# A change to a kernel

A Trainium2 kernel in raw Bass for eight cores. Each change is traced through the code before it is run; then its result is given, and at the end why.

## The inputs

The reference program's inputs, by name, type and shape, before any split over the cores:

~~~text
dense_ctx: float32 [2048, 16]
ids: int32 [2048, 32]
tbl_0: float32 [12500, 256]
tbl_1: float32 [1000, 256]
tbl_2: float32 [1250, 256]
tbl_3: float32 [12500, 256]
tbl_4: float32 [1250, 256]
tbl_5: float32 [1250, 256]
tbl_6: float32 [1000, 256]
tbl_7: float32 [12500, 256]
tbl_8: float32 [12500, 256]
tbl_9: float32 [1250, 256]
tbl_10: float32 [1250, 256]
tbl_11: float32 [1250, 256]
tbl_12: float32 [1250, 256]
tbl_13: float32 [1250, 256]
tbl_14: float32 [1250, 256]
tbl_15: float32 [1250, 256]
tbl_16: float32 [1250, 256]
tbl_17: float32 [12500, 256]
tbl_18: float32 [1000, 256]
tbl_19: float32 [1250, 256]
tbl_20: float32 [12500, 256]
tbl_21: float32 [12500, 256]
tbl_22: float32 [1250, 256]
tbl_23: float32 [1000, 256]
tbl_24: float32 [1000, 256]
tbl_25: float32 [1000, 256]
tbl_26: float32 [1250, 256]
tbl_27: float32 [1250, 256]
tbl_28: float32 [1000, 256]
tbl_29: float32 [1250, 256]
tbl_30: float32 [1250, 256]
tbl_31: float32 [1000, 256]
W_top1: float32 [512, 512]
b_top1: float32 [512]
W_top2: float32 [512, 256]
b_top2: float32 [256]
W_top3: float32 [256, 1]
~~~

## The kernel

This version passes the check below.

~~~python
from contextlib import ExitStack
import concourse.bass as bass
from concourse import mybir
P = 128
F32 = mybir.dt.float32
F32R = mybir.dt.float32r
I32 = mybir.dt.int32
U32 = mybir.dt.uint32
ALU = mybir.AluOpType
ACT = mybir.ActivationFunctionType
CORES = 8
N_FEAT = 32
DEPTH = 256
HALVES = DEPTH // P
N_DENSE = 16
TILES = 2
ROWS = TILES * P
LOOKED = (1, 6, 18, 23, 24)
N_LOOK = len(LOOKED)
GATHERED = tuple(f for f in range(N_FEAT) if f not in LOOKED)
F = len(GATHERED)
SLOTS = GATHERED + LOOKED
ROW_TILES = 8
CHUNKS = 2 * N_LOOK
CHUNK_TILES = ROW_TILES // 2
GATHERS = ROWS * F // P
UNITS = GATHERS // 2
UNIT = 2 * P
LAST_UNIT = UNITS - 1
assert UNITS * UNIT == ROWS * F
X_RING = 28
PACE = 200
STAGE_RING = 3
PART_RING = 5
ONEHOT_RING = 4
IDS_FIRST = 2
QUAD = P // N_FEAT
Q = P // QUAD
QUADS = TILES * Q
GROUP = 4
GROUPS = QUADS // GROUP
TILE_GROUPS = Q // GROUP
K_TILES = 4
B = 8
BLOCKS = ((8, 0), (16, 0), (24, 0), (24, 16))
SQUARES = (8, 24)
EARLY_BLOCKS, LATE_BLOCKS = (1, 2), (0, 3)
T_COLUMNS = (slice(16, 24), slice(24, 32), slice(0, 16))
T_PIECES = len(T_COLUMNS)
WARM_FIRST, WARM_LAST = 28, 8
LOOK_AT = {n: (2 * n, 2 * n + 1) for n in range(N_LOOK)}
DOTS_FROM = N_LOOK - 1
QUADS_A_STEP = 5
def quads_until(step):
    if step < DOTS_FROM:
        return 0
    whole = UNIT * min(step, UNITS) // F // QUAD
    return whole if step >= UNITS else min(whole, QUADS_A_STEP * (step - DOTS_FROM + 1))
def groups_until(step):
    return quads_until(step) // GROUP
FIRST_DONE = next(step for step in range(UNITS) if quads_until(step) >= Q)
STAGES = (None, None, "turn", "layer1a", "layer1b", "layer2", "layer3")
FIRST_TILE_AT = {FIRST_DONE + k: what for k, what in enumerate(STAGES)}
LAYER1_PARTS = {"layer1a": (0, 1), "layer1b": (2, 3)}
def by_dve(u):
    if u <= DOTS_FROM:
        return u in (DOTS_FROM - 2, DOTS_FROM)
    if FIRST_DONE < u <= FIRST_DONE + 2:
        return False
    return u % 2 == 0 and u != LAST_UNIT
def copied_by_dve(u):
    return sum(by_dve(v) or v == LAST_UNIT for v in range(u))
def copied_by_act(u):
    return sum(not by_dve(v) for v in range(u))
def unit_spans(u):
    spans, at = [], 0
    while at < UNIT:
        row, slot = divmod(UNIT * u + at, F)
        left = UNIT - at
        if slot or left < F:
            piece = (at, row, 1, slot, min(F - slot, left))
        else:
            piece = (at, row, left // F, 0, F)
        spans.append(piece)
        at += piece[2] * piece[4]
    return spans
def row_places():
    return [(q // Q, Q * j + q % Q) for q in range(QUADS) for j in range(QUAD)]
def operand_rows():
    def row(a, b):
        i, m = sorted((SLOTS[a], SLOTS[b]))
        return i * (2 * N_FEAT - i - 1) // 2 + (m - i - 1)
    n_pairs = N_FEAT * (N_FEAT - 1) // 2
    rows = []
    for m0, i0 in BLOCKS:
        for m in range(m0, m0 + B):
            for i in range(i0, i0 + 2 * B):
                if m == i:
                    rows.append(n_pairs + B * SQUARES.index(m0) + m - m0)
                elif m0 <= i < m:
                    rows.append(row(i - B, m - B))
                else:
                    rows.append(row(i, m))
    assert sorted(rows) == list(range(n_pairs + N_DENSE))
    return rows
def build(nc, ids, ids_looked, joined, tables, dense, w1, b1, w2, b2, w3, y):
    H1, H2 = w1.shape[2], w2.shape[2]
    M1, M2 = H1 // P, H2 // P
    TABLE_P = tables[0].shape[0]
    TABLE_SPLIT = TABLE_P // 16 * 16
    with ExitStack() as ctx:
        def sb(name, shape, dt=F32):
            return ctx.enter_context(nc.sbuf_tensor(name, shape, dt))
        def ps(name, shape):
            return ctx.enter_context(nc.psum_tensor(name, shape, F32))
        def sem(name):
            return ctx.enter_context(nc.semaphore(name))
        ids_sb = sb("ids_sb", [P, 2, GATHERS], I32)
        rows_sb = sb("rows_sb", [P, GATHERS], U32)
        X = sb("X", [P, X_RING, DEPTH])
        pace = sb("pace", [P, PACE])
        XT = sb("XT", [P, HALVES, ROWS, N_FEAT])
        ids_all = sb("ids_all", [P, N_LOOK, ROWS], I32)
        row_of = sb("row_of", [P, ROW_TILES])
        stage = [sb(f"stage{k}", [P, ROW_TILES, DEPTH]) for k in range(STAGE_RING)]
        def chunk_of(q):
            n, c = divmod(q, 2)
            return stage[n % STAGE_RING][0:TABLE_P, CHUNK_TILES * c:CHUNK_TILES * (c + 1), :]
        part_hi = [sb(f"part_hi{k}", [P, CHUNK_TILES, DEPTH], F32R) for k in range(PART_RING)]
        part_lo = [sb(f"part_lo{k}", [P, CHUNK_TILES, DEPTH], F32R) for k in range(PART_RING)]
        onehot = [sb(f"onehot{k}", [P, CHUNK_TILES, ROWS], F32R) for k in range(ONEHOT_RING)]
        Z = sb("Z", [P, N_FEAT, Q])
        T = sb("T", [P, 2, N_FEAT, N_FEAT // 2])
        TT = sb("TT", [P, K_TILES, P])
        h1 = sb("h1", [P, M1, P])
        h2 = sb("h2", [P, M2, P])
        y_sb = sb("y_sb", [1, TILES, P])
        dense_sb = sb("dense_sb", [P, TILES, N_DENSE])
        w1_sb = sb("w1_sb", [P, K_TILES, H1])
        w2_sb = sb("w2_sb", [P, M1, H2])
        w3_sb = sb("w3_sb", [P, M2])
        b1_sb = sb("b1_sb", [P, M1])
        b2_sb = sb("b2_sb", [P, M2])
        ident = sb("ident", [P, P])
        below = sb("below", [P, B, B])
        xt_ps = [ps(f"xt_ps{k}", [P, HALVES, UNIT]) for k in range(2)]
        dots_ps = [ps(f"dots_ps{k}", [P, GROUP, P]) for k in range(2)]
        def turned_rows(u, h):
            return xt_ps[h][:, 0, :] if u == LAST_UNIT else xt_ps[u % 2][:, h, :]
        banks = [ps(f"bank{k}", [P, 4, P]) for k in range(4)]
        look_ps = [[banks[2 * k + h][:, 0:2, :].rearrange("p a b -> p (a b)") for h in range(HALVES)] for k in range(2)]
        turn_banks = [banks[0:3], [xt_ps[0][:, :, :].rearrange("p h (k b) -> p (h k) b", b=P),
                                   dots_ps[0],
                                   xt_ps[1][:, :, :].rearrange("p h (k b) -> p (h k) b", b=P)]]
        TURNED_AT = {EARLY_BLOCKS[0]: (0, 0), EARLY_BLOCKS[1]: (1, 0), LATE_BLOCKS[0]: (2, 0), LATE_BLOCKS[1]: (2, 1)}
        H2_BANK = (0, 1)
        Y_BANK = 2
        WARM_BANK = 3
        ids_landed = sem("ids_landed")
        ids_all_landed = sem("ids_all_landed")
        ids_rest_landed = sem("ids_rest_landed")
        table_landed = [sem(f"table_landed{n}") for n in range(N_LOOK)]
        dense_landed = sem("dense_landed")
        w1_landed = sem("w1_landed")
        w2_landed = sem("w2_landed")
        small_landed = sem("small_landed")
        gathered = [sem(f"gathered{g}") for g in range(GATHERS)]
        paced = sem("paced")
        rows_ready = sem("rows_ready")
        row_of_ready = sem("row_of_ready")
        hi_ready = sem("hi_ready")
        lo_ready = sem("lo_ready")
        onehot_ready = sem("onehot_ready")
        looked_up = sem("looked_up")
        looked_stored = sem("looked_stored")
        ident_zeroed = sem("ident_zeroed")
        ident_ready = sem("ident_ready")
        below_ready = sem("below_ready")
        turned = sem("turned")
        xt_by_dve = sem("xt_by_dve")
        xt_by_act = sem("xt_by_act")
        dots_done = sem("dots_done")
        z_by_dve = sem("z_by_dve")
        z_by_act = sem("z_by_act")
        z_turned = sem("z_turned")
        squares_set = sem("squares_set")
        t_ready = sem("t_ready")
        c_turned = sem("c_turned")
        tt_by_dve = sem("tt_by_dve")
        tt_by_act = sem("tt_by_act")
        h1_summed = sem("h1_summed")
        h1_by_act = sem("h1_by_act")
        h1_by_dve = sem("h1_by_dve")
        h2_summed = sem("h2_summed")
        h2_by_act = sem("h2_by_act")
        h2_by_dve = sem("h2_by_dve")
        y_summed = sem("y_summed")
        y_ready = sem("y_ready")
        y_stored = sem("y_stored")
        block = ctx.enter_context(nc.Block())
        @block.sync
        def _(sp):
            def load_table(n):
                if n >= STAGE_RING:
                    sp.wait_ge(lo_ready, 2 * (n - STAGE_RING + 1))
                for rows in (slice(0, TABLE_SPLIT), slice(TABLE_SPLIT, TABLE_P)):
                    sp.dma_start(stage[n % STAGE_RING][rows, :, :], tables[n][rows, :, :]).then_inc(table_landed[n], 16)
            sp.dma_start(ids_sb[:, :, :], ids).then_inc(ids_landed, 16)
            def load_ids(n, end):
                sp.dma_start(ids_all[:, n:end, :],
                             ids_looked[:, n:end, :].broadcast_to([P, end - n, ROWS])).then_inc(ids_rest_landed if n else ids_all_landed, 16)
            load_ids(0, IDS_FIRST)
            load_table(0)
            load_ids(IDS_FIRST, N_LOOK)
            for n in range(1, N_LOOK):
                load_table(n)
            sp.dma_start(dense_sb[:, :, :], dense).then_inc(dense_landed, 16)
            sp.dma_start(w1_sb[:, :, :], w1).then_inc(w1_landed, 16)
            sp.dma_start(w2_sb[:, :, :], w2).then_inc(w2_landed, 16)
            sp.dma_start(b1_sb[:, :], b1).then_inc(small_landed, 16)
            sp.dma_start(b2_sb[:, :], b2).then_inc(small_landed, 16)
            sp.dma_start(w3_sb[:, :], w3).then_inc(small_landed, 16)
            sp.wait_ge(y_ready, TILES)
            sp.dma_start(y, y_sb[:, :, :].rearrange("o t b -> o (t b)")).then_inc(y_stored, 16)
            sp.wait_ge(y_stored, 16)
        @block.gpsimd
        def _(pool):
            pool.iota(row_of[:, :], pattern=[[1, ROW_TILES]], base=0, channel_multiplier=ROW_TILES,
                      allow_small_or_imprecise_dtypes=True).then_inc(row_of_ready, 1)
            pool.memset(ident[:, :], 0.0).then_inc(ident_zeroed, 1)
            pool.wait_ge(ident_zeroed, 1)
            pool.affine_select(out=ident[:, :], in_=ident[:, :], compare_op=ALU.not_equal, fill=1.0,
                               base=0, pattern=[[-1, P]], channel_multiplier=1).then_inc(ident_ready, 1)
            pool.memset(below[:, :, :], 1.0).then_inc(below_ready, 1)
            pool.wait_ge(below_ready, 1)
            pool.affine_select(out=below[:, :, :], in_=below[:, :, :], compare_op=ALU.is_gt, fill=0.0, base=0,
                               pattern=[[1, B], [-1, B]], channel_multiplier=0).then_inc(below_ready, 1)
            pool.wait_ge(rows_ready, 1)
            for g in range(GATHERS):
                if g > 0:
                    if g >= X_RING and g % 2 == 0:
                        pool.wait_ge(turned, (g - X_RING) // 2 + 1)
                    pool.memset(pace[:, :], 0.0).then_inc(paced, 1)
                    pool.wait_ge(paced, g)
                pool.indirect_dma_start(
                    X[:, g % X_RING, :], None, joined, bass.IndirectOffsetOnAxis(rows_sb[:, g:g + 1], 0)
                ).then_inc(gathered[g], 16)
        @block.tensor
        def _(pe):
            def wait_copied(u):
                if copied_by_dve(u):
                    pe.wait_ge(xt_by_dve, copied_by_dve(u))
                if copied_by_act(u):
                    pe.wait_ge(xt_by_act, copied_by_act(u))
            def turn_unit(u):
                if u >= 2:
                    wait_copied(u if u == LAST_UNIT else u - 1)
                for e in range(2):
                    g = 2 * u + e
                    pe.wait_ge(gathered[g], 16)
                    for h in range(HALVES):
                        last = pe.transpose(turned_rows(u, h)[:, e * P:(e + 1) * P], X[:, g % X_RING, h * P:(h + 1) * P],
                                            ident[:, :])
                last.then_inc(turned, 1)
            def keep_warm(turns):
                for _ in range(turns):
                    pe.transpose(banks[WARM_BANK][:, 0, :], ident[:, :], ident[:, :])
            def look_up(q):
                n, c = divmod(q, 2)
                pe.wait_ge(onehot_ready, q + 1)
                for part, ready in ((part_hi, hi_ready), (part_lo, lo_ready)):
                    pe.wait_ge(ready, q + 1)
                    for h in range(HALVES):
                        if c == 0 and n > 1 and part is part_hi:
                            pe.wait_ge(looked_stored, HALVES * (n - 2) + h + 1)
                        for r in range(CHUNK_TILES):
                            last = pe.matmul(look_ps[n % 2][h], part[q % PART_RING][0:TABLE_P, r, h * P:(h + 1) * P],
                                             onehot[q % ONEHOT_RING][0:TABLE_P, r, :],
                                             start=c == 0 and part is part_hi and r == 0,
                                             stop=c == 1 and part is part_lo and r == CHUNK_TILES - 1)
                        if part is part_lo:
                            last.then_inc(looked_up, 1)
            def dots(first, end):
                for q in range(first, end):
                    g, place = divmod(q, GROUP)
                    if q == 0:
                        pe.wait_ge(looked_stored, HALVES * N_LOOK)
                    if g >= 2 and place == 0:
                        pe.wait_ge(z_by_dve, g - 1)
                        pe.wait_ge(z_by_act, g - 1)
                    for h in range(HALVES):
                        rows = XT[:, h, QUAD * q:QUAD * (q + 1), :].rearrange("p b f -> p (b f)")
                        last = pe.matmul(dots_ps[g % 2][:, place, :], rows, rows,
                                         start=(h == 0), stop=(h == HALVES - 1))
                    if place == GROUP - 1:
                        last.then_inc(dots_done, 1)
            def turn_c(t, blocks):
                if t > 0:
                    pe.wait_ge(y_ready, t)
                for k in blocks:
                    bank, place = TURNED_AT[k]
                    m0, i0 = BLOCKS[k]
                    if k in EARLY_BLOCKS:
                        pe.wait_ge(z_turned, T_PIECES * t + EARLY_BLOCKS.index(k) + 1)
                    else:
                        pe.wait_ge(t_ready, t + 1)
                    pe.transpose(turn_banks[t][bank][:, place, :], T[:, i0 // (2 * B), m0:m0 + B, :].rearrange("p m i -> p (m i)"),
                                 ident[:, :]).then_inc(c_turned, 1)
            def layer1(t, m, blocks):
                for k in blocks:
                    if k in EARLY_BLOCKS:
                        pe.wait_ge(tt_by_act, len(EARLY_BLOCKS) * t + EARLY_BLOCKS.index(k) + 1)
                    else:
                        pe.wait_ge(tt_by_dve, t + 1)
                    last = pe.matmul(banks[m][:, m, :], w1_sb[:, k, m * P:(m + 1) * P], TT[:, k, :],
                                     start=(k == EARLY_BLOCKS[0]), stop=(k == LATE_BLOCKS[-1]))
                if LATE_BLOCKS[-1] in blocks:
                    last.then_inc(h1_summed, 1)
            def layer2(t):
                for k in range(M1):
                    if k == 0:
                        pe.wait_ge(h1_by_dve, M1 // 2 * t + 1)
                    pe.wait_ge((h1_by_act, h1_by_dve)[k % 2], M1 // 2 * t + k // 2 + 1)
                    for m in range(M2):
                        last = pe.matmul(banks[H2_BANK[m]][:, m, :], w2_sb[:, k, m * P:(m + 1) * P], h1[:, k, :],
                                         start=(k == 0), stop=(k == M1 - 1))
                        if k == M1 - 1:
                            last.then_inc(h2_summed, 1)
            def layer3(t):
                for k in range(M2):
                    pe.wait_ge((h2_by_act, h2_by_dve)[k], t + 1)
                    last = pe.matmul(banks[Y_BANK][0:1, 3, :], w3_sb[:, k:k + 1], h2[:, k, :],
                                     start=(k == 0), stop=(k == M2 - 1))
                last.then_inc(y_summed, 1)
            pe.wait_ge(ident_ready, 1)
            keep_warm(WARM_FIRST)
            for step in range(UNITS):
                for q in LOOK_AT.get(step, ()):
                    look_up(q)
                turn_unit(step)
                if quads_until(step) > quads_until(step - 1):
                    wait_copied(step)
                    dots(quads_until(step - 1), quads_until(step))
                what = FIRST_TILE_AT.get(step)
                if what == "turn":
                    turn_c(0, EARLY_BLOCKS + LATE_BLOCKS)
                if what == "layer1a":
                    pe.wait_ge(w1_landed, 16)
                    pe.wait_ge(w2_landed, 16)
                    pe.wait_ge(small_landed, 48)
                for m in LAYER1_PARTS.get(what, ()):
                    layer1(0, m, EARLY_BLOCKS + LATE_BLOCKS)
                if what == "layer2":
                    layer2(0)
                if what == "layer3":
                    layer3(0)
            wait_copied(UNITS)
            dots(quads_until(UNITS - 1), QUADS)
            keep_warm(WARM_LAST)
            turn_c(TILES - 1, EARLY_BLOCKS)
            for k in EARLY_BLOCKS:
                for m in range(M1):
                    layer1(TILES - 1, m, (k,))
                    if k == EARLY_BLOCKS[1] and m == 0:
                        turn_c(TILES - 1, LATE_BLOCKS)
            for m in range(M1):
                layer1(TILES - 1, m, LATE_BLOCKS)
            layer2(TILES - 1)
            layer3(TILES - 1)
        def copy_turned(engine_copy, u):
            for at, row, rows, slot, slots in unit_spans(u):
                done = engine_copy(XT[:, :, row:row + rows, slot:slot + slots],
                                   xt_ps[u % 2][:, :, at:at + rows * slots].rearrange("p h (b f) -> p h b f", f=slots))
            return done
        def copy_last_turned(engine_copy, h):
            for at, row, rows, slot, slots in unit_spans(LAST_UNIT):
                done = engine_copy(XT[:, h, row:row + rows, slot:slot + slots],
                                   turned_rows(LAST_UNIT, h)[:, at:at + rows * slots].rearrange("p (b f) -> p b f", f=slots))
            return done
        def copy_dots(engine_copy, g, samples):
            first = GROUP * g % Q
            for j in samples:
                own = slice(N_FEAT * j, N_FEAT * (j + 1))
                done = engine_copy(Z[own, :, first:first + GROUP].rearrange("p m q -> p q m"), dots_ps[g % 2][own, :, own])
            return done
        @block.vector
        def _(dve):
            def make_lo(q):
                dve.wait_ge(hi_ready, q + 1)
                dve.tensor_tensor(part_lo[q % PART_RING][0:TABLE_P], chunk_of(q),
                                  part_hi[q % PART_RING][0:TABLE_P].bitcast(F32), ALU.subtract).then_inc(lo_ready, 1)
            def make_onehot(q):
                n, c = divmod(q, 2)
                if n == IDS_FIRST and c == 0:
                    dve.wait_ge(ids_rest_landed, 16)
                if q >= ONEHOT_RING:
                    dve.wait_ge(looked_up, HALVES * (q - ONEHOT_RING + 1))
                rows = row_of[0:TABLE_P, CHUNK_TILES * c:CHUNK_TILES * (c + 1)].rearrange("p (r o) -> p r o", o=1)
                each = ids_all[0:TABLE_P, n:n + 1, :]
                shape = [TABLE_P, CHUNK_TILES, ROWS]
                dve.tensor_tensor(onehot[q % ONEHOT_RING][0:TABLE_P, :, :], each.broadcast_to(shape), rows.broadcast_to(shape),
                                  ALU.is_equal).then_inc(onehot_ready, 1)
            def group_dots(g):
                dve.wait_ge(dots_done, g + 1)
                copy_dots(dve.tensor_copy, g, range(0, QUAD // 2)).then_inc(z_by_dve, 1)
            def turn_z(t):
                dve.wait_ge(z_by_dve, TILE_GROUPS * (t + 1))
                dve.wait_ge(z_by_act, TILE_GROUPS * (t + 1))
                if t > 0:
                    dve.wait_ge(c_turned, K_TILES * t)
                for columns in T_COLUMNS:
                    dve.transpose(T[:, :, columns, :].rearrange("p c m i -> p m c i"), Z[:, columns, :]).then_inc(z_turned, 1)
                if t == 0:
                    dve.wait_ge(below_ready, 2)
                    dve.wait_ge(dense_landed, 16)
                dve.wait_ge(z_turned, T_PIECES * (t + 1))
                def square(m):
                    return T[:, m // (2 * B), m:m + B, m % (2 * B):m % (2 * B) + B]
                for m in SQUARES:
                    done = dve.copy_predicated(square(m), below[:, :, :].bitcast(U32), square(m - B))
                done.then_inc(squares_set, 1)
                dve.wait_ge(squares_set, t + 1)
                for s, m in enumerate(SQUARES):
                    half = T[:, m // (2 * B), :, :].rearrange("p m i -> p (m i)")
                    at = m * 2 * B + m % (2 * B)
                    diagonal = half[:, at:at + (B - 1) * (2 * B + 1) + 1:2 * B + 1]
                    done = dve.tensor_copy(diagonal, dense_sb[:, t, B * s:B * s + B])
                done.then_inc(t_ready, 1)
            def operand(t):
                dve.wait_ge(c_turned, K_TILES * (t + 1))
                dve.tensor_copy(TT[:, 0:K_TILES:3, :], turn_banks[t][2][:, 0:2, :]).then_inc(tt_by_dve, 1)
            def relu1(t, m):
                dve.wait_ge(h1_summed, M1 * t + m + 1)
                dve.tensor_scalar(h1[:, m, :], banks[m][:, m, :], b1_sb[:, m:m + 1], 0.0,
                                  ALU.add, ALU.max).then_inc(h1_by_dve, 1)
            def relu2(t):
                m = 1
                dve.wait_ge(h2_summed, M2 * t + m + 1)
                dve.tensor_scalar(h2[:, m, :], banks[H2_BANK[m]][:, m, :], b2_sb[:, m:m + 1], 0.0,
                                  ALU.add, ALU.max).then_inc(h2_by_dve, 1)
            dve.wait_ge(ids_landed, 16)
            dve.tensor_tensor(rows_sb[:, :], ids_sb[:, 0, :], ids_sb[:, 1, :], ALU.add).then_inc(rows_ready, 1)
            dve.wait_ge(row_of_ready, 1)
            dve.wait_ge(ids_all_landed, 16)
            make_onehot(0)
            make_onehot(1)
            make_lo(0)
            make_lo(1)
            for q in range(2, ONEHOT_RING):
                make_onehot(q)
                make_lo(q)
            for step in range(UNITS):
                if by_dve(step):
                    dve.wait_ge(turned, step + 1)
                    copy_turned(dve.tensor_copy, step).then_inc(xt_by_dve, 1)
                if step == LAST_UNIT:
                    dve.wait_ge(turned, step + 1)
                    copy_last_turned(dve.tensor_copy, 0).then_inc(xt_by_dve, 1)
                for q in LOOK_AT.get(step, ()):
                    if q + ONEHOT_RING < CHUNKS:
                        make_onehot(q + ONEHOT_RING)
                        make_lo(q + ONEHOT_RING)
                for g in range(groups_until(step - 1), groups_until(step)):
                    group_dots(g)
                    if g == TILE_GROUPS - 1:
                        turn_z(0)
                what = FIRST_TILE_AT.get(step)
                if what == "turn":
                    operand(0)
                if what == "layer1a":
                    dve.wait_ge(small_landed, 48)
                for m in LAYER1_PARTS.get(what, ()):
                    if m % 2 == 1:
                        relu1(0, m)
                if what == "layer2":
                    relu2(0)
            for g in range(groups_until(UNITS - 1), GROUPS):
                group_dots(g)
            turn_z(TILES - 1)
            operand(TILES - 1)
            for m in range(1, M1, 2):
                relu1(TILES - 1, m)
            relu2(TILES - 1)
        @block.scalar
        def _(act):
            def copy(dst, src):
                return act.activation(dst, src, ACT.Copy)
            def make_hi(q):
                act.wait_ge(table_landed[q // 2], 32)
                if q >= PART_RING:
                    act.wait_ge(looked_up, HALVES * (q - PART_RING + 1))
                copy(part_hi[q % PART_RING][0:TABLE_P], chunk_of(q)).then_inc(hi_ready, 1)
            def store_looked(n):
                for h in range(HALVES):
                    act.wait_ge(looked_up, HALVES * (2 * n + 1) + h + 1)
                    copy(XT[:, h, :, F + n], look_ps[n % 2][h]).then_inc(looked_stored, 1)
            def group_dots(g):
                act.wait_ge(dots_done, g + 1)
                if g == TILE_GROUPS:
                    act.wait_ge(z_turned, T_PIECES)
                copy_dots(copy, g, range(QUAD // 2, QUAD)).then_inc(z_by_act, 1)
            def operand(t):
                for e, k in enumerate(EARLY_BLOCKS):
                    act.wait_ge(c_turned, K_TILES * t + e + 1)
                    copy(TT[:, k, :], turn_banks[t][e][:, 0, :]).then_inc(tt_by_act, 1)
            def relu1(t, m):
                act.wait_ge(h1_summed, M1 * t + m + 1)
                act.activation(h1[:, m, :], banks[m][:, m, :], ACT.Relu,
                               bias=b1_sb[:, m:m + 1]).then_inc(h1_by_act, 1)
            def relu2(t):
                m = 0
                act.wait_ge(h2_summed, M2 * t + m + 1)
                act.activation(h2[:, m, :], banks[H2_BANK[m]][:, m, :], ACT.Relu,
                               bias=b2_sb[:, m:m + 1]).then_inc(h2_by_act, 1)
            def out(t):
                act.wait_ge(y_summed, t + 1)
                copy(y_sb[:, t, :], banks[Y_BANK][0:1, 3, :]).then_inc(y_ready, 1)
            for q in range(ONEHOT_RING):
                make_hi(q)
            for step in range(UNITS):
                for q in LOOK_AT.get(step, ()):
                    if q % 2 == 1:
                        store_looked(q // 2)
                if step == LAST_UNIT:
                    act.wait_ge(turned, step + 1)
                    copy_last_turned(copy, 1).then_inc(xt_by_act, 1)
                elif not by_dve(step):
                    act.wait_ge(turned, step + 1)
                    copy_turned(copy, step).then_inc(xt_by_act, 1)
                for q in LOOK_AT.get(step, ()):
                    if q + ONEHOT_RING < CHUNKS:
                        make_hi(q + ONEHOT_RING)
                for g in range(groups_until(step - 1), groups_until(step)):
                    group_dots(g)
                what = FIRST_TILE_AT.get(step)
                if what == "turn":
                    operand(0)
                if what == "layer1a":
                    act.wait_ge(small_landed, 48)
                for m in LAYER1_PARTS.get(what, ()):
                    if m % 2 == 0:
                        relu1(0, m)
                if what == "layer2":
                    relu2(0)
                if what == "layer3":
                    out(0)
            for g in range(groups_until(UNITS - 1), GROUPS):
                group_dots(g)
            operand(TILES - 1)
            for m in range(0, M1, 2):
                relu1(TILES - 1, m)
            relu2(TILES - 1)
            out(TILES - 1)
def kernel(**inputs):
    import numpy as np
    import concourse.bacc as bacc
    from concourse.bass_utils import run_bass_kernel_spmd
    nc = bacc.Bacc("TRN2", target_bir_lowering=False, num_devices=1)
    per_core = [{} for _ in range(CORES)]
    def given(name, parts):
        parts = [np.ascontiguousarray(a) for a in parts]
        for arrays, a in zip(per_core, parts):
            arrays[name] = a
        return nc.dram_tensor(name, parts[0].shape, mybir.dt.from_np(parts[0].dtype), kind="ExternalInput").ap()
    def same(name, a):
        return given(name, [np.ascontiguousarray(a)] * CORES)
    joined = [np.asarray(inputs[f"tbl_{f}"]) for f in GATHERED]
    before = np.cumsum([0] + [t.shape[0] for t in joined[:-1]]).astype(np.int32)
    def pairs(a):
        return a.reshape(GATHERS, P).T
    ids_in = np.asarray(inputs["ids"])
    assert ids_in.shape[0] == CORES * ROWS
    ids = ids_in[:, list(GATHERED)].reshape(CORES, ROWS, F)
    before = pairs(np.broadcast_to(before, (ROWS, F)))
    ids = given("ids", [np.stack([pairs(ids[c]), before], axis=1) for c in range(CORES)])
    ids_looked = given("ids_looked", list(ids_in[:, list(LOOKED)].reshape(CORES, ROWS, N_LOOK).transpose(0, 2, 1)[:, None]))
    joined = same("joined", np.concatenate(joined, axis=0))
    tables = [np.asarray(inputs[f"tbl_{f}"]) for f in LOOKED]
    tables = [same(f"tbl_{f}", t.reshape(-1, ROW_TILES, DEPTH)) for f, t in zip(LOOKED, tables)]
    tile, lane = np.array(row_places()).T
    dense_in = np.asarray(inputs["dense_ctx"]).reshape(CORES, ROWS, N_DENSE)
    dense = np.empty((CORES, P, TILES, N_DENSE), dense_in.dtype)
    dense[:, lane, tile] = dense_in
    dense = given("dense_ctx", list(dense))
    def by_partition(w):
        return w.reshape(-1, P, w.shape[1]).transpose(1, 0, 2)
    w1 = same("w1", by_partition(np.asarray(inputs["W_top1"])[operand_rows()]))
    b1 = same("b1", np.asarray(inputs["b_top1"]).reshape(-1, P).T)
    w2 = same("w2", by_partition(np.asarray(inputs["W_top2"])))
    b2 = same("b2", np.asarray(inputs["b_top2"]).reshape(-1, P).T)
    w3 = same("w3", np.asarray(inputs["W_top3"]).reshape(-1, P).T)
    y = nc.dram_tensor("y", (1, ROWS), F32, kind="ExternalOutput").ap()
    build(nc, ids, ids_looked, joined, tables, dense, w1, b1, w2, b2, w3, y)
    result = run_bass_kernel_spmd(nc, per_core, core_ids=list(range(CORES)))
    y = np.stack([r["y"][0] for r in result.results])
    return y[:, tile * P + lane].reshape(-1, 1)
~~~

## The check

Each version is built for the chip and then run in the instruction-level simulator with its race detector on. The run must end, and the outputs must be finite and agree with the reference within bounds. A version can fail by a data race, a semaphore race, a deadlock, NaN or inf, wrong values, a read of memory that it has not written, or a refusal by the build. The simulator fills memory that was never written with NaN and refuses most reads of bytes that still belong to an earlier tile.

## Change 1, to the kernel above

~~~diff
--- before.py
+++ after.py
@@ -13,8 +13,7 @@
 DEPTH = 256
 HALVES = DEPTH // P
 N_DENSE = 16
-TILES = 2
-ROWS = TILES * P
+ROWS = 2 * P
 LOOKED = (1, 6, 18, 23, 24)
 N_LOOK = len(LOOKED)
 GATHERED = tuple(f for f in range(N_FEAT) if f not in LOOKED)
@@ -29,17 +28,27 @@
 LAST_UNIT = UNITS - 1
 assert UNITS * UNIT == ROWS * F
 X_RING = 28
-PACE = 200
+PACE = 320
 STAGE_RING = 3
 PART_RING = 5
 ONEHOT_RING = 4
 IDS_FIRST = 2
 QUAD = P // N_FEAT
 Q = P // QUAD
-QUADS = TILES * Q
+QUADS = ROWS // QUAD
+TILE_QUADS = (Q, Q // 2, Q // 2)
+TILES = len(TILE_QUADS)
+TILE_END = tuple(sum(TILE_QUADS[:t + 1]) for t in range(TILES))
 GROUP = 4
 GROUPS = QUADS // GROUP
-TILE_GROUPS = Q // GROUP
+GROUPS_END = tuple(end // GROUP for end in TILE_END)
+assert TILE_END[-1] == QUADS
+def tile_of(q):
+    return next(t for t in range(TILES) if q < TILE_END[t])
+def first_of(t):
+    return TILE_END[t] - TILE_QUADS[t]
+def columns_of(t):
+    return QUAD * TILE_QUADS[t]
 K_TILES = 4
 B = 8
 BLOCKS = ((8, 0), (16, 0), (24, 0), (24, 16))
@@ -58,15 +67,17 @@
     return whole if step >= UNITS else min(whole, QUADS_A_STEP * (step - DOTS_FROM + 1))
 def groups_until(step):
     return quads_until(step) // GROUP
-FIRST_DONE = next(step for step in range(UNITS) if quads_until(step) >= Q)
-STAGES = (None, None, "turn", "layer1a", "layer1b", "layer2", "layer3")
-FIRST_TILE_AT = {FIRST_DONE + k: what for k, what in enumerate(STAGES)}
+DONE_AT = tuple(next(step for step in range(UNITS) if quads_until(step) >= TILE_END[t]) for t in range(TILES - 1))
+STAGES = ((None, None, "turn", "layer1a", "layer1b", "layer2", "layer3"),
+          (None, "turn", "layer1a", "layer1b", "layer2", "layer3"))
+TILE_AT = {DONE_AT[t] + k: (t, what) for t in range(TILES - 1) for k, what in enumerate(STAGES[t])}
+assert len(TILE_AT) == sum(len(stages) for stages in STAGES) and max(TILE_AT) < UNITS
 LAYER1_PARTS = {"layer1a": (0, 1), "layer1b": (2, 3)}
 def by_dve(u):
     if u <= DOTS_FROM:
         return u in (DOTS_FROM - 2, DOTS_FROM)
-    if FIRST_DONE < u <= FIRST_DONE + 2:
-        return False
+    if any(done < u <= done + 2 for done in DONE_AT):
+        return u == LAST_UNIT - 1
     return u % 2 == 0 and u != LAST_UNIT
 def copied_by_dve(u):
     return sum(by_dve(v) or v == LAST_UNIT for v in range(u))
@@ -85,7 +96,9 @@
         at += piece[2] * piece[4]
     return spans
 def row_places():
-    return [(q // Q, Q * j + q % Q) for q in range(QUADS) for j in range(QUAD)]
+    return [(tile_of(q), Q * j + q - first_of(tile_of(q))) for q in range(QUADS) for j in range(QUAD)]
+def y_index():
+    return [QUAD * first_of(t) + lane // Q * TILE_QUADS[t] + lane % Q for t, lane in row_places()]
 def operand_rows():
     def row(a, b):
         i, m = sorted((SLOTS[a], SLOTS[b]))
@@ -129,12 +142,14 @@
         part_hi = [sb(f"part_hi{k}", [P, CHUNK_TILES, DEPTH], F32R) for k in range(PART_RING)]
         part_lo = [sb(f"part_lo{k}", [P, CHUNK_TILES, DEPTH], F32R) for k in range(PART_RING)]
         onehot = [sb(f"onehot{k}", [P, CHUNK_TILES, ROWS], F32R) for k in range(ONEHOT_RING)]
-        Z = sb("Z", [P, N_FEAT, Q])
+        Z_first = sb("Z_first", [P, N_FEAT, Q])
+        Z_late = stage[STAGE_RING - 1][:, 0:N_FEAT * Q // DEPTH, :].rearrange("p r (m q) -> p (r m) q", q=Q)
+        Z = (Z_first, Z_first, Z_late)
         T = sb("T", [P, 2, N_FEAT, N_FEAT // 2])
         TT = sb("TT", [P, K_TILES, P])
         h1 = sb("h1", [P, M1, P])
         h2 = sb("h2", [P, M2, P])
-        y_sb = sb("y_sb", [1, TILES, P])
+        y_sb = sb("y_sb", [1, ROWS])
         dense_sb = sb("dense_sb", [P, TILES, N_DENSE])
         w1_sb = sb("w1_sb", [P, K_TILES, H1])
         w2_sb = sb("w2_sb", [P, M1, H2])
@@ -149,7 +164,7 @@
             return xt_ps[h][:, 0, :] if u == LAST_UNIT else xt_ps[u % 2][:, h, :]
         banks = [ps(f"bank{k}", [P, 4, P]) for k in range(4)]
         look_ps = [[banks[2 * k + h][:, 0:2, :].rearrange("p a b -> p (a b)") for h in range(HALVES)] for k in range(2)]
-        turn_banks = [banks[0:3], [xt_ps[0][:, :, :].rearrange("p h (k b) -> p (h k) b", b=P),
+        turn_banks = [banks[0:3], banks[0:3], [xt_ps[0][:, :, :].rearrange("p h (k b) -> p (h k) b", b=P),
                                    dots_ps[0],
                                    xt_ps[1][:, :, :].rearrange("p h (k b) -> p (h k) b", b=P)]]
         TURNED_AT = {EARLY_BLOCKS[0]: (0, 0), EARLY_BLOCKS[1]: (1, 0), LATE_BLOCKS[0]: (2, 0), LATE_BLOCKS[1]: (2, 1)}
@@ -221,7 +236,7 @@
             sp.dma_start(b2_sb[:, :], b2).then_inc(small_landed, 16)
             sp.dma_start(w3_sb[:, :], w3).then_inc(small_landed, 16)
             sp.wait_ge(y_ready, TILES)
-            sp.dma_start(y, y_sb[:, :, :].rearrange("o t b -> o (t b)")).then_inc(y_stored, 16)
+            sp.dma_start(y, y_sb[:, :]).then_inc(y_stored, 16)
             sp.wait_ge(y_stored, 16)
         @block.gpsimd
         def _(pool):
@@ -312,7 +327,7 @@
                         pe.wait_ge(tt_by_act, len(EARLY_BLOCKS) * t + EARLY_BLOCKS.index(k) + 1)
                     else:
                         pe.wait_ge(tt_by_dve, t + 1)
-                    last = pe.matmul(banks[m][:, m, :], w1_sb[:, k, m * P:(m + 1) * P], TT[:, k, :],
+                    last = pe.matmul(banks[m][:, m, 0:columns_of(t)], w1_sb[:, k, m * P:(m + 1) * P], TT[:, k, 0:columns_of(t)],
                                      start=(k == EARLY_BLOCKS[0]), stop=(k == LATE_BLOCKS[-1]))
                 if LATE_BLOCKS[-1] in blocks:
                     last.then_inc(h1_summed, 1)
@@ -322,14 +337,15 @@
                         pe.wait_ge(h1_by_dve, M1 // 2 * t + 1)
                     pe.wait_ge((h1_by_act, h1_by_dve)[k % 2], M1 // 2 * t + k // 2 + 1)
                     for m in range(M2):
-                        last = pe.matmul(banks[H2_BANK[m]][:, m, :], w2_sb[:, k, m * P:(m + 1) * P], h1[:, k, :],
+                        last = pe.matmul(banks[H2_BANK[m]][:, m, 0:columns_of(t)], w2_sb[:, k, m * P:(m + 1) * P],
+                                         h1[:, k, 0:columns_of(t)],
                                          start=(k == 0), stop=(k == M1 - 1))
                         if k == M1 - 1:
                             last.then_inc(h2_summed, 1)
             def layer3(t):
                 for k in range(M2):
                     pe.wait_ge((h2_by_act, h2_by_dve)[k], t + 1)
-                    last = pe.matmul(banks[Y_BANK][0:1, 3, :], w3_sb[:, k:k + 1], h2[:, k, :],
+                    last = pe.matmul(banks[Y_BANK][0:1, 3, 0:columns_of(t)], w3_sb[:, k:k + 1], h2[:, k, 0:columns_of(t)],
                                      start=(k == 0), stop=(k == M2 - 1))
                 last.then_inc(y_summed, 1)
             pe.wait_ge(ident_ready, 1)
@@ -337,23 +353,25 @@
             for step in range(UNITS):
                 for q in LOOK_AT.get(step, ()):
                     look_up(q)
-                turn_unit(step)
+                if step != LAST_UNIT:
+                    turn_unit(step)
                 if quads_until(step) > quads_until(step - 1):
                     wait_copied(step)
                     dots(quads_until(step - 1), quads_until(step))
-                what = FIRST_TILE_AT.get(step)
+                t, what = TILE_AT.get(step, (0, None))
                 if what == "turn":
-                    turn_c(0, EARLY_BLOCKS + LATE_BLOCKS)
-                if what == "layer1a":
+                    turn_c(t, EARLY_BLOCKS + LATE_BLOCKS)
+                if what == "layer1a" and t == 0:
                     pe.wait_ge(w1_landed, 16)
                     pe.wait_ge(w2_landed, 16)
                     pe.wait_ge(small_landed, 48)
                 for m in LAYER1_PARTS.get(what, ()):
-                    layer1(0, m, EARLY_BLOCKS + LATE_BLOCKS)
+                    layer1(t, m, EARLY_BLOCKS + LATE_BLOCKS)
                 if what == "layer2":
-                    layer2(0)
+                    layer2(t)
                 if what == "layer3":
-                    layer3(0)
+                    layer3(t)
+            turn_unit(LAST_UNIT)
             wait_copied(UNITS)
             dots(quads_until(UNITS - 1), QUADS)
             keep_warm(WARM_LAST)
@@ -378,11 +396,15 @@
                                    turned_rows(LAST_UNIT, h)[:, at:at + rows * slots].rearrange("p (b f) -> p b f", f=slots))
             return done
         def copy_dots(engine_copy, g, samples):
-            first = GROUP * g % Q
+            t = tile_of(GROUP * g)
+            first = GROUP * g - first_of(t)
             for j in samples:
                 own = slice(N_FEAT * j, N_FEAT * (j + 1))
-                done = engine_copy(Z[own, :, first:first + GROUP].rearrange("p m q -> p q m"), dots_ps[g % 2][own, :, own])
+                done = engine_copy(Z[t][own, :, first:first + GROUP].rearrange("p m q -> p q m"), dots_ps[g % 2][own, :, own])
             return done
+        def lanes_of(t, ap, packed=False):
+            step = TILE_QUADS[t] if packed else Q
+            return ap.rearrange("p k (j q) -> p k j q", q=step)[:, :, :, 0:TILE_QUADS[t]]
         @block.vector
         def _(dve):
             def make_lo(q):
@@ -404,12 +426,12 @@
                 dve.wait_ge(dots_done, g + 1)
                 copy_dots(dve.tensor_copy, g, range(0, QUAD // 2)).then_inc(z_by_dve, 1)
             def turn_z(t):
-                dve.wait_ge(z_by_dve, TILE_GROUPS * (t + 1))
-                dve.wait_ge(z_by_act, TILE_GROUPS * (t + 1))
+                dve.wait_ge(z_by_dve, GROUPS_END[t])
+                dve.wait_ge(z_by_act, GROUPS_END[t])
                 if t > 0:
                     dve.wait_ge(c_turned, K_TILES * t)
                 for columns in T_COLUMNS:
-                    dve.transpose(T[:, :, columns, :].rearrange("p c m i -> p m c i"), Z[:, columns, :]).then_inc(z_turned, 1)
+                    dve.transpose(T[:, :, columns, :].rearrange("p c m i -> p m c i"), Z[t][:, columns, :]).then_inc(z_turned, 1)
                 if t == 0:
                     dve.wait_ge(below_ready, 2)
                     dve.wait_ge(dense_landed, 16)
@@ -428,15 +450,16 @@
                 done.then_inc(t_ready, 1)
             def operand(t):
                 dve.wait_ge(c_turned, K_TILES * (t + 1))
-                dve.tensor_copy(TT[:, 0:K_TILES:3, :], turn_banks[t][2][:, 0:2, :]).then_inc(tt_by_dve, 1)
+                dve.tensor_copy(lanes_of(t, TT[:, 0:K_TILES:3, 0:columns_of(t)], packed=True),
+                                lanes_of(t, turn_banks[t][2][:, 0:2, :])).then_inc(tt_by_dve, 1)
             def relu1(t, m):
                 dve.wait_ge(h1_summed, M1 * t + m + 1)
-                dve.tensor_scalar(h1[:, m, :], banks[m][:, m, :], b1_sb[:, m:m + 1], 0.0,
+                dve.tensor_scalar(h1[:, m, 0:columns_of(t)], banks[m][:, m, 0:columns_of(t)], b1_sb[:, m:m + 1], 0.0,
                                   ALU.add, ALU.max).then_inc(h1_by_dve, 1)
             def relu2(t):
                 m = 1
                 dve.wait_ge(h2_summed, M2 * t + m + 1)
-                dve.tensor_scalar(h2[:, m, :], banks[H2_BANK[m]][:, m, :], b2_sb[:, m:m + 1], 0.0,
+                dve.tensor_scalar(h2[:, m, 0:columns_of(t)], banks[H2_BANK[m]][:, m, 0:columns_of(t)], b2_sb[:, m:m + 1], 0.0,
                                   ALU.add, ALU.max).then_inc(h2_by_dve, 1)
             dve.wait_ge(ids_landed, 16)
             dve.tensor_tensor(rows_sb[:, :], ids_sb[:, 0, :], ids_sb[:, 1, :], ALU.add).then_inc(rows_ready, 1)
@@ -453,27 +476,26 @@
                 if by_dve(step):
                     dve.wait_ge(turned, step + 1)
                     copy_turned(dve.tensor_copy, step).then_inc(xt_by_dve, 1)
-                if step == LAST_UNIT:
-                    dve.wait_ge(turned, step + 1)
-                    copy_last_turned(dve.tensor_copy, 0).then_inc(xt_by_dve, 1)
                 for q in LOOK_AT.get(step, ()):
                     if q + ONEHOT_RING < CHUNKS:
                         make_onehot(q + ONEHOT_RING)
                         make_lo(q + ONEHOT_RING)
                 for g in range(groups_until(step - 1), groups_until(step)):
                     group_dots(g)
-                    if g == TILE_GROUPS - 1:
-                        turn_z(0)
-                what = FIRST_TILE_AT.get(step)
+                    if g + 1 in GROUPS_END:
+                        turn_z(GROUPS_END.index(g + 1))
+                t, what = TILE_AT.get(step, (0, None))
                 if what == "turn":
-                    operand(0)
-                if what == "layer1a":
+                    operand(t)
+                if what == "layer1a" and t == 0:
                     dve.wait_ge(small_landed, 48)
                 for m in LAYER1_PARTS.get(what, ()):
                     if m % 2 == 1:
-                        relu1(0, m)
+                        relu1(t, m)
                 if what == "layer2":
-                    relu2(0)
+                    relu2(t)
+            dve.wait_ge(turned, UNITS)
+            copy_last_turned(dve.tensor_copy, 0).then_inc(xt_by_dve, 1)
             for g in range(groups_until(UNITS - 1), GROUPS):
                 group_dots(g)
             turn_z(TILES - 1)
@@ -496,35 +518,33 @@
                     copy(XT[:, h, :, F + n], look_ps[n % 2][h]).then_inc(looked_stored, 1)
             def group_dots(g):
                 act.wait_ge(dots_done, g + 1)
-                if g == TILE_GROUPS:
+                if g == GROUPS_END[0]:
                     act.wait_ge(z_turned, T_PIECES)
                 copy_dots(copy, g, range(QUAD // 2, QUAD)).then_inc(z_by_act, 1)
             def operand(t):
                 for e, k in enumerate(EARLY_BLOCKS):
                     act.wait_ge(c_turned, K_TILES * t + e + 1)
-                    copy(TT[:, k, :], turn_banks[t][e][:, 0, :]).then_inc(tt_by_act, 1)
+                    copy(lanes_of(t, TT[:, k:k + 1, 0:columns_of(t)], packed=True),
+                         lanes_of(t, turn_banks[t][e][:, 0:1, :])).then_inc(tt_by_act, 1)
             def relu1(t, m):
                 act.wait_ge(h1_summed, M1 * t + m + 1)
-                act.activation(h1[:, m, :], banks[m][:, m, :], ACT.Relu,
+                act.activation(h1[:, m, 0:columns_of(t)], banks[m][:, m, 0:columns_of(t)], ACT.Relu,
                                bias=b1_sb[:, m:m + 1]).then_inc(h1_by_act, 1)
             def relu2(t):
                 m = 0
                 act.wait_ge(h2_summed, M2 * t + m + 1)
-                act.activation(h2[:, m, :], banks[H2_BANK[m]][:, m, :], ACT.Relu,
+                act.activation(h2[:, m, 0:columns_of(t)], banks[H2_BANK[m]][:, m, 0:columns_of(t)], ACT.Relu,
                                bias=b2_sb[:, m:m + 1]).then_inc(h2_by_act, 1)
             def out(t):
                 act.wait_ge(y_summed, t + 1)
-                copy(y_sb[:, t, :], banks[Y_BANK][0:1, 3, :]).then_inc(y_ready, 1)
+                copy(y_sb[:, QUAD * first_of(t):QUAD * TILE_END[t]], banks[Y_BANK][0:1, 3, 0:columns_of(t)]).then_inc(y_ready, 1)
             for q in range(ONEHOT_RING):
                 make_hi(q)
             for step in range(UNITS):
                 for q in LOOK_AT.get(step, ()):
                     if q % 2 == 1:
                         store_looked(q // 2)
-                if step == LAST_UNIT:
-                    act.wait_ge(turned, step + 1)
-                    copy_last_turned(copy, 1).then_inc(xt_by_act, 1)
-                elif not by_dve(step):
+                if step != LAST_UNIT and not by_dve(step):
                     act.wait_ge(turned, step + 1)
                     copy_turned(copy, step).then_inc(xt_by_act, 1)
                 for q in LOOK_AT.get(step, ()):
@@ -532,18 +552,20 @@
                         make_hi(q + ONEHOT_RING)
                 for g in range(groups_until(step - 1), groups_until(step)):
                     group_dots(g)
-                what = FIRST_TILE_AT.get(step)
+                t, what = TILE_AT.get(step, (0, None))
                 if what == "turn":
-                    operand(0)
-                if what == "layer1a":
+                    operand(t)
+                if what == "layer1a" and t == 0:
                     act.wait_ge(small_landed, 48)
                 for m in LAYER1_PARTS.get(what, ()):
                     if m % 2 == 0:
-                        relu1(0, m)
+                        relu1(t, m)
                 if what == "layer2":
-                    relu2(0)
+                    relu2(t)
                 if what == "layer3":
-                    out(0)
+                    out(t)
+            act.wait_ge(turned, UNITS)
+            copy_last_turned(copy, 1).then_inc(xt_by_act, 1)
             for g in range(groups_until(UNITS - 1), GROUPS):
                 group_dots(g)
             operand(TILES - 1)
@@ -579,7 +601,7 @@
     tables = [same(f"tbl_{f}", t.reshape(-1, ROW_TILES, DEPTH)) for f, t in zip(LOOKED, tables)]
     tile, lane = np.array(row_places()).T
     dense_in = np.asarray(inputs["dense_ctx"]).reshape(CORES, ROWS, N_DENSE)
-    dense = np.empty((CORES, P, TILES, N_DENSE), dense_in.dtype)
+    dense = np.zeros((CORES, P, TILES, N_DENSE), dense_in.dtype)
     dense[:, lane, tile] = dense_in
     dense = given("dense_ctx", list(dense))
     def by_partition(w):
@@ -593,4 +615,4 @@
     build(nc, ids, ids_looked, joined, tables, dense, w1, b1, w2, b2, w3, y)
     result = run_bass_kernel_spmd(nc, per_core, core_ids=list(range(CORES)))
     y = np.stack([r["y"][0] for r in result.results])
-    return y[:, tile * P + lane].reshape(-1, 1)
+    return y[:, y_index()].reshape(-1, 1)
~~~

### Trace

1. The hunks:
- Constants: `PACE` 320, tiles of (32, 16, 16) quads, `GROUPS_END`, helpers `tile_of`, `first_of`, `columns_of`.
- Schedule: `DONE_AT`, `TILE_AT`, new `by_dve`.
- Host: `row_places`, `y_index`, `dense` zero-filled.
- Buffers: `Z_first`, `Z_late` (a view of `stage[2]`), `y_sb` flat, three entries in `turn_banks`.
- PE: `columns_of(t)` on matmuls; last `turn_unit` moved behind the loop.
- `copy_dots`, `turn_z`: `Z[t]` and `GROUPS_END`.
- `operand`: `lanes_of`; relu and `out` narrowed.
- DVE and ACT: last copies moved behind the loop; tile 1 run inside it.

2. Schedule numbers. F = 27, GATHERS = 54, UNITS = 27, LAST_UNIT = 26. `quads_until` gives 30 at step 13, 33 at 14, 47 at 20, 49 at 21, 52 at 22, 59 at 25, 61 at 26, 64 at 27. So `DONE_AT` = (14, 21). Tile 0 occupies steps 14 to 20 and tile 1 steps 21 to 26: 13 keys, maximum 26, so the assertion holds. `by_dve` is true for 2, 4, 6, 8, 10, 12, 14, 18, 20 and 24; units 15, 16, 22 and 23 go to ACT. The new `u == LAST_UNIT - 1` is never true inside the windows. All engines use the same function, so the counts agree.

3. Does moving the last unit make a cycle? At step 26 PE runs `wait_copied(26)`, dots 59 and 60, then `layer3(1)`. Unit 25 is ACT's at step 25. ACT at step 26 takes group 14 (quads 56 to 59, completed by that dots call) and `out(1)`, which waits `y_summed` 2 from `layer3(1)`. Then PE issues `turn_unit(26)`, after `wait_copied(26)`; both engines wait `turned` 27. Gathers 52 and 53 need `turned` (52-28)//2+1 = 13. No loop of waits.

4. Does tile 1 deadlock at steps 21 and 22? Group 11 closes at step 21 (quads 44 to 47), and DVE runs `turn_z(1)` after it, waiting `z_by_act` 12 and `c_turned` 4. PE gave `c_turned` 4 at step 16. PE `turn_c(1)` at step 22 waits `y_ready` 1, from `out(0)` at ACT step 20, and `t_ready` 2. DVE `operand(1)` at step 22 waits `c_turned` 8. This closes.

5. Are shared banks and `TT` ordered in tile 1? `turn_c(1)` writes banks 0 to 2 after `y_ready` 1, which follows every tile 0 evacuation through the h1, h2 and y waits. `layer1(1, 0, …)` overwrites bank 0 only after `tt_by_act` 3, then waits `tt_by_dve` 2 before its late blocks. The Trainium skill's PSUM page says to guard two engines by bank and quadrant; these waits do so. For tile 2, `turn_c` uses `xt_ps` and `dots_ps[0]` after `z_turned` 7 and 8; DVE's `turn_z(2)` waits all 16 groups on both engines, so those banks are drained. `TT` is rewritten only after `c_turned` 5 or 9, behind the earlier layer 3.

6. `Z_first` reuse: tile 1's group 8 on ACT waits `z_turned` 3 at `g == GROUPS_END[0]`; DVE itself waited `z_turned` 3 inside `turn_z(0)`. Ordered.

7. Space. In bytes per partition, with H1 = 512 and H2 = 256 as the loops imply: X 28672, XT 65536, ids_all 5120, row_of 32, stages 24576, parts 40960, onehot 16384, Z and T 8192, TT and h1 4096, h2 and y 2048, dense 192, w1 8192, w2 4096, w3 and biases 32, ident 512, below 256, pace 1280, ids and rows 648. The total is 210824, against about 208 KiB usable by the Trainium skill's SBUF page. It fits by about 2,000.

8. Index maps. Quad 50 is in tile 2 at offset 2, lanes 32j+2. `lanes_of` takes lanes 0 to 15 of each 32 and packs 64 columns, so sample j lands at 16j+2. `y_index` gives 4·48 + 16j + 2 and `out(2)` writes `y_sb` 192 to 255. Consistent. `dense` zero-fills unused lanes.

9. Who writes `Z_late` before its reads? `stage[2]` receives only table 2 (tables 3 and 4 go to stages 0 and 1). Its readers are `make_hi(4)`, `make_hi(5)`, `make_lo(4)` and `make_lo(5)`; the look-ups wait on `hi_ready` and `lo_ready`, and dots of group 12 come later on PE, so writes of `Z_late` follow them. No race. The view is 4·256 = 32·32 floats, legal.

10. Is all that `turn_z(2)` reads written? It runs `dve.transpose(…, Z[t][:, columns, :])` over 128 partitions and all 32 quad columns. `copy_dots` for groups 12 to 15 has `first` 0, 4, 8, 12, so only columns 0 to 15 are written. Columns 16 to 31 hold what the table load left. For tile 1 the matching columns of `Z_first` hold tile 0's finite values. For `Z_late` the loads are `stage[…][rows]` with `rows` in `slice(0, TABLE_SPLIT)` and `slice(TABLE_SPLIT, TABLE_P)`: partitions 0 to TABLE_P-1 only.

11. Can TABLE_P be 128? `TABLE_SPLIT = TABLE_P // 16 * 16` would then be 128 and the second DMA would be empty, while `make_hi` waits `table_landed` 32 from two DMAs. The code thus implies a TABLE_P that is no multiple of 16, below 128. For 125, say, partitions 125 to 127 of `stage[2]` are never written, and every other access is cut with `[0:TABLE_P]`. Columns 16 to 31 there are NaN fill when the transpose reads them.

12. Would it stay harmless? The 32x32 transpose puts those values in lanes 112 to 127 of T, features 29 to 31, unused lanes that `lanes_of` drops after the PE transpose. Even if the outputs stayed finite, the read itself takes in unwritten bytes, and the check names that.

13. Weighing: schedule, banks and semaphores close. The transpose of `Z_late` reads unwritten partitions at or above TABLE_P on every schedule, first at `turn_z(2)`. The table height here is inferred from the split. The forecast is a refused read of unwritten memory, with a NaN report as the neighbouring way for the same fault to appear.

Verdict before the run: it reads memory that it has not written, or goes out of bounds (chance of passing: 13 in 100).

### Result

The version read memory that it had not written, or went out of bounds.

~~~text
RuntimeError: Attempt to read data for sbuf tensor stage2 (id: 15) accessed memory that's partially uninitialized
~~~

## Trying a fix

Steps 10 and 11 found this fault. The message's `stage2` is `stage[STAGE_RING - 1]`, over which `Z_late` lies; `turn_z(2)` transposes 32 columns of it, while `copy_dots` fills only 0 to 15. The repair must write columns 16 to 31 on all partitions, after the table's last reader and before that transpose.

~~~diff
--- before.py
+++ after.py
@@ -434,4 +434,6 @@
                     dve.transpose(T[:, :, columns, :].rearrange("p c m i -> p m c i"), Z[t][:, columns, :]).then_inc(z_turned, 1)
                 if t == 0:
+                    dve.wait_ge(lo_ready, CHUNKS)
+                    dve.memset(Z[TILES - 1][:, :, TILE_QUADS[TILES - 1]:Q], 0.0)
                     dve.wait_ge(below_ready, 2)
                     dve.wait_ge(dense_landed, 16)
~~~

`lo_ready` 10 follows every read of `stage[2]`. The zeros precede `z_by_dve` 9; PE waits for `z_by_dve` 11 before group 12, so the ACT copies follow, and `turn_z(2)` waits for `z_by_dve` 16. All ten `make_lo` calls come before step 14, so no deadlock arises, and no buffer is added. The risk is a later fault in tile 2 that the refused read hid; the traced index maps and waits make that less likely. Chance of passing: 84 in 100.

The patched version passed the check.

The patched version passed, so the check found no second fault in tile 2; it was not run on a chip. It cures the read and keeps the view of `stage[2]` and the narrow tiles, at one extra fill. "must write columns 16 to 31 on all partitions" is false: only partitions from `TABLE_P` upward lacked a writer there. `lo_ready` 6 would already follow the readers of that table; waiting for 10 is more than needed.

## Why change 1 failed

The rule, a refused read of unwritten bytes, comes from the check. In the kernel before change 1, `Z` had its own buffer and each tile filled all `Q` columns.

Chip harm is unclear, not run. The stale values reach only lanes that `lanes_of` drops, but the PE transpose sits between, which the Trainium skill's tensor engine page writes as `in.T @ identity`; whether a stale NaN would spread through it was not tried.

The trace in hindsight. The forecast was right. Steps 10 and 11 decided it.

Step 11 is false in "partitions 125 to 127 of `stage[2]` are never written" and "every other access is cut with `[0:TABLE_P]`". `copy_dots` writes columns 0 to 15, the columns that step 10 names, through `Z_late` on all 128 partitions; only columns 16 to 31 stay unwritten there. Step 13 repeats the slip in "reads unwritten partitions at or above TABLE_P".

`TABLE_P` itself was inferred from the split, and 125 was an example. The message fits a height below 128. Step 12's harmlessness stays open: the first run stopped at the read, and the patched version fills those columns with zeros.

To carry over. When a buffer is made a view of a retired one and tiles become narrower, compare the partitions and columns that each earlier writer covers with the full extent of every later read, including lanes whose results are discarded.
